# A change to a kernel

A Trainium2 kernel in Tile for eight cores. Each change is traced through the code before it is run; then its result is given, and at the end why.

## The inputs

From the reference program:

~~~python
kernel_name = 'mk_vit_tower_cls_d1_tok_img768_r4_ffe6b0'
~~~

The reference program's inputs, by name, type and shape, before any split over the cores:

~~~text
x: bfloat16 [8, 3, 128, 128]
cls_tok: bfloat16 [1, 1, 192]
L0_tok_W: bfloat16 [768, 192]
L0_tok_b: bfloat16 [192]
L0_tok_positions: bfloat16 [1, 192, 14, 14]
L0_tok_cls_embedding: bfloat16 [1, 1, 192]
L0_attn_Wqr: bfloat16 [192, 192]
L0_attn_Wqi: bfloat16 [192, 192]
L0_attn_Wkr: bfloat16 [192, 192]
L0_attn_Wki: bfloat16 [192, 192]
L0_attn_Wv: bfloat16 [192, 192]
L0_ffn_attn_q: bfloat16 [4, 192, 768]
L0_ffn_attn_k: bfloat16 [4, 192, 768]
L0_ffn_attn_v: bfloat16 [4, 192, 768]
L0_ffn_attn_o: bfloat16 [4, 768, 192]
L0_ffn_ffn_wi: bfloat16 [4, 192, 768]
L0_ffn_ffn_wo: bfloat16 [4, 768, 192]
L0_ffn_ln1: bfloat16 [4, 192]
L0_ffn_ln2: bfloat16 [4, 192]
L0_ffn_ln_f: bfloat16 [192]
L0_ffn_rel_emb: bfloat16 [32, 12]
L0_ffn_gate_w: bfloat16 [2, 192, 8]
L0_ffn_moe_w1: bfloat16 [2, 8, 192, 768]
L0_ffn_moe_w2: bfloat16 [2, 8, 768, 192]
~~~

## The kernel

This version passes the check below.

~~~python
import ml_dtypes
import numpy as np
import concourse.bass as bass
from concourse.libnrt import TRN2_NUM_CORES_PER_NODE as NODE, PhysicalAddress, get_dma_mask_from_physical, logical_to_physical_core_id
from concourse import mybir
BF = mybir.dt.bfloat16
F32 = mybir.dt.float32
AF = mybir.ActivationFunctionType
OP = mybir.AluOpType
AX = mybir.AxisListType
ET = mybir.EngineType
N = 66
D = 192
H = 12
L = 4
E = 8
FF = 768
NEG_BUCKETS = [0, 1, 2, 3, 4, 5, 6, 7, 8, 8, 8, 8, 9, 9, 9, 9, 10, 10, 10, 10, 10, 10, 10] + [11] * 9 + [12] * 14 + [13] * 18 + [14] * 2
POS_BUCKETS = [0] + [b + 16 for b in NEG_BUCKETS[1:]]
def input_shard_spec():
    return {"x": (("core_a", "core_b", "hbm"), None, None, None)}
def _consts():
    oh = np.zeros((32, 262), np.float32)
    for i in range(131):
        d = i - 65
        b = POS_BUCKETS[d] if d >= 0 else NEG_BUCKETS[-d]
        oh[b, i] = 1.0
        oh[b, 131 + 130 - i] = 1.0
    c = np.zeros((128, 268), np.float32)
    c[:, 0:128] = np.eye(128)
    for j in range(N):
        c[j, 128 + N - 1 - j] = 1.0
    c[0, 194] = 1.0
    c[1, 195] = 1.0
    c[2, 196 : 194 + N] = 1.0
    c[0:N, 260:268] = np.arange(8)
    return c.astype(ml_dtypes.bfloat16), oh.astype(ml_dtypes.bfloat16)
def kernel(tc, ins, outs):
    nc = tc.nc
    out = outs[0]
    cst_np, oh_np = _consts()
    cst_d = nc.inline_tensor(cst_np, name="cst")
    oh_d = nc.inline_tensor(oh_np, name="oh")
    idf_d = nc.inline_tensor(np.eye(96, 128, dtype=np.float32), name="idf")
    scr = nc.dram_tensor("bias_scr", [12, 262], BF)
    with (
        tc.tile_pool(name="w", bufs=1) as wp,
        tc.tile_pool(name="lw", bufs=3) as lwp,
        tc.tile_pool(name="mw", bufs=8) as mwp,
        tc.tile_pool(name="sb", bufs=2) as sp,
        tc.tile_pool(name="ph", bufs=1, space=bass.MemoryType.PSUM) as php,
        tc.tile_pool(name="pa", bufs=7, space=bass.MemoryType.PSUM) as pap,
    ):
        with tc.manual_schedule(engines={ET.PE, ET.Activation, ET.DVE, ET.Pool, ET.SP}):
            mine = _body(tc, nc, ins, scr, cst_d, oh_d, idf_d, wp, lwp, mwp, sp, php, pap)
        every = mwp.tile([33, 8, 2 * D], BF, name="every", tag="w1")
        nc.gpsimd.memset(every[:].bitcast(F32), 0.0)
        with tc.collective(replica_groups=[list(range(8))], shared_outs=[every[:]], sems=1) as cc:
            (recv,) = cc.sems
            for arm in tc.SwitchCoreId([ET.Pool], n=4 * NODE):
                rank = arm.logical % 8
                home = arm.logical - rank
                phys = logical_to_physical_core_id(home, arm.node_id_4, trn_type="TRN2")
                mask = get_dma_mask_from_physical(arm.pa.phys, phys)
                to = PhysicalAddress.from_phys(phys)
                if rank > 0:
                    cc.remote_dma(every[:, rank, :], mine[:], remote_sem=recv, pid=to.pnc, routing_id=to.rid, dma_engine_mask=mask)
                else:
                    cc.wait_entry_barrier(synchronizes=[every[:]])
                    total = 0
                    for r in range(1, 8):
                        peer = logical_to_physical_core_id(home + r, arm.node_id_4, trn_type="TRN2")
                        total += bin(get_dma_mask_from_physical(peer, phys)).count("1")
                    cc.wait_inc(recv, total, acquire=[every[:]])
        nc.gpsimd.dma_start(out=out[0, :, :].rearrange("(p s) f -> p (s f)", s=2), in_=mine[:])
        nc.sync.dma_start(out=out[:, :, :].rearrange("r (p s) f -> p r (s f)", s=2)[:, 1:, :], in_=every[:, 1:, :])
def _body(tc, nc, ins, scr, cst_d, oh_d, idf_d, wp, lwp, mwp, sp, php, pap):
    V, S, G, T = nc.vector, nc.scalar, nc.gpsimd, nc.tensor
    def ps(shape, dt=F32):
        return pap.tile(shape, dt, name="pa", tag="pa")
    def wt(shape, name, dt=BF):
        return wp.tile(shape, dt, name=name)
    def st(shape, name, dt=F32):
        return sp.tile(shape, dt, name=name, tag=name)
    def mm(o, lhsT, rhs, start=False, stop=True):
        T.matmul(o, lhsT, rhs, start=start, stop=stop, skip_group_check=True)
    x2 = lwp.tile([96, 2, FF], BF, name="x2", tag="wv")[:].rearrange("p a b -> p (a b)")
    xin = ins["x"]
    def load_x(r, c, eng):
        eng.dma_start(
            out=x2[r * 48 + c * 16 : r * 48 + (c + 1) * 16, 8 - 8 * r : 1032 - 8 * r].rearrange("p (a w) -> p a w", a=8),
            in_=xin[0, c, :, :].rearrange("(a i) w -> i a w", i=16),
        )
    wtok_t = wt([96, 8 * D + 32], "wtok")
    wtok = wtok_t[:, 0 : 8 * D].rearrange("p (j d) -> p j d", d=D)
    wtv = ins["L0_tok_W"][:, :].rearrange("(p r j) d -> r p (j d)", j=8, r=2)
    cst = wt([128, 268], "cst_sb")
    posf = wt([96, 2, 14, 14], "posf")
    rows = wt([3, D], "rows")
    relb = wt([32, H], "relb")
    oh = wt([32, 262], "oh_sb")
    lnr = wt([9, D], "lnr")
    idf = wt([96, 128], "idf_sb", F32)
    aw = {nm: wt([96, 2, D], "aw" + nm) for nm in ("Wqr", "Wqi", "Wkr", "Wki", "Wv")}
    def load_aw(nm, eng):
        pat = "(c p) d -> p c d" if nm == "Wv" else "(p c) d -> p c d"
        eng.dma_start(out=aw[nm][:], in_=ins["L0_attn_" + nm][:, :].rearrange(pat, p=96))
    nc.sync.dma_start(out=wtok_t[:, 0 : 8 * D], in_=wtv)
    load_x(0, 2, G)
    load_x(1, 2, G)
    for c in range(2):
        load_x(0, c, nc.scalar)
        load_x(1, c, nc.sync)
    nc.sync.dma_start(out=posf[:], in_=ins["L0_tok_positions"][0].rearrange("(c p) a b -> p c a b", p=96))
    nc.scalar.dma_start(out=cst[:], in_=cst_d[:])
    G.dma_start(out=rows[0:1, :], in_=ins["cls_tok"][0, :, :])
    G.dma_start(out=rows[1:2, :], in_=ins["L0_tok_cls_embedding"][0, :, :])
    G.dma_start(out=rows[2:3, :], in_=ins["L0_tok_b"][:].unsqueeze(0))
    load_aw("Wkr", nc.sync)
    load_aw("Wki", nc.sync)
    load_aw("Wqr", nc.sync)
    load_aw("Wqi", nc.sync)
    load_aw("Wv", nc.sync)
    S.preload_act_table_set("natural_log_exp_and_others")
    G.dma_start(out=relb[:], in_=ins["L0_ffn_rel_emb"][:, :])
    G.dma_start(out=oh[:], in_=oh_d[:])
    G.dma_start(out=lnr[0:4, :], in_=ins["L0_ffn_ln1"][:, :])
    G.dma_start(out=lnr[4:8, :], in_=ins["L0_ffn_ln2"][:, :])
    G.dma_start(out=lnr[8:9, :], in_=ins["L0_ffn_ln_f"][:].unsqueeze(0))
    gw = {}
    def late_loads():
        G.dma_start(out=idf[:], in_=idf_d[:])
        for m in range(2):
            gw[2 * m + 1] = wt([96, 2, E], f"gw{m}")
            G.dma_start(out=gw[2 * m + 1][:], in_=ins["L0_ffn_gate_w"][m].rearrange("(c p) e -> p c e", p=96))
    late_loads()
    wq, wk, wv, wo, wi, wf = [], [], [], [], [], []
    w1, w2 = {}, {}
    biasR = wt([N, H, N], "biasR")
    biasT = wt([N, H, N], "biasT")
    tb = wt([12, 262], "tb")
    def padded(pool, name, tag, n):
        t = pool.tile([128, n + 32], BF, name=name, tag=tag)
        G.memset(t[:, n : n + 32], 0.0)
        return t
    def load_layer(l):
        for lst, nm, key in ((wq, "wq", "attn_q"), (wk, "wk", "attn_k"), (wv, "wv", "attn_v")):
            t = lwp.tile([96, 2, FF], BF, name=f"{nm}{l}", tag=nm)
            nc.sync.dma_start(out=t[:], in_=ins["L0_ffn_" + key][l].rearrange("(c p) f -> p c f", p=96))
            lst.append(t)
        t = padded(lwp, f"wo{l}", "wo", 6 * D)
        nc.sync.dma_start(out=t[:, 0 : 6 * D].rearrange("p (t d) -> p t d", d=D), in_=ins["L0_ffn_attn_o"][l].rearrange("(t p) d -> p t d", p=128))
        wo.append(t)
        if l == 0:
            nc.sync.dma_start(out=scr[:, :], in_=tb[:])
        t = lwp.tile([96, 2, FF], BF, name=f"wi{l}", tag="wi")
        nc.sync.dma_start(out=t[:], in_=ins["L0_ffn_ffn_wi"][l].rearrange("(c p) f -> p c f", p=96))
        wi.append(t)
        t = padded(lwp, f"wf{l}", "wf", 6 * D)
        nc.sync.dma_start(out=t[:, 0 : 6 * D].rearrange("p (t x) -> p t x", t=3), in_=ins["L0_ffn_ffn_wo"][l].rearrange("(t p s) d -> p t (s d)", p=128, s=2))
        wf.append(t)
        if l == 0:
            scr_t = scr[:, :].tensor
            nc.sync.dma_start(out=biasR[:], in_=bass.AP(scr_t, 0, [[1, N], [262, H], [1, N]]))
            nc.sync.dma_start(out=biasT[:], in_=bass.AP(scr_t, 131, [[1, N], [262, H], [1, N]]))
    def load_moe(l):
        m = l // 2
        w1[l], w2[l] = [], []
        for e in range(0, E, 2):
            a = mwp.tile([96, 2, 2, FF], BF, name=f"w1_{m}_{e}", tag="w1")
            b = padded(mwp, f"w2_{m}_{e}", "w2", 12 * D)
            nc.sync.dma_start(out=a[:], in_=ins["L0_ffn_moe_w1"][m, e : e + 2].rearrange("e (c p) f -> p e c f", p=96))
            nc.sync.dma_start(out=b[:, 0 : 12 * D].rearrange("p (e t x) -> p e t x", e=2, t=3), in_=ins["L0_ffn_moe_w2"][m, e : e + 2].rearrange("e (t p s) d -> p e t (s d)", p=128, s=2))
            w1[l] += [a[:, 0], a[:, 1]]
            w2[l] += [b[:, 0 : 6 * D + 32], b[:, 6 * D : 12 * D + 32]]
    ident = cst[:, 0:128]
    i66 = cst[0:N, 0:N]
    i96 = cst[0:96, 0:96]
    anti = cst[0:N, 128 : 128 + N]
    sel = cst[0:3, 194 : 194 + N]
    ones_t = wt([128, 512], "ones")
    V.memset(ones_t[:], 1.0)
    ones = ones_t[0:96, 0:128]
    def bank():
        return ps([128, 512])
    def warm(n, t=None):
        t = t or bank()
        for _ in range(n):
            T.matmul(t[:], ones_t[:, 0:128], ones_t[:], start=True, stop=True)
    epst = {}
    for e_ in (1e-5 - 1e-11,):
        t = wt([128, 1], f"eps{len(epst)}", F32)
        V.memset(t[:], e_)
        epst[e_] = t
    epsw = {}
    for e_ in (1e-5, 1e-6, 1e-11):
        t = wt([96, 128], f"epsw{len(epsw)}")
        V.memset(t[:], 0.0)
        left = D * e_ / (1.0 + 1e-6 if e_ == 1e-11 else 1.0)
        for r in (0, 32, 64):
            part = float(ml_dtypes.bfloat16(left))
            V.memset(t[r : r + 1, :], part)
            left -= part
        epsw[e_] = t
    def add_eps(o, e_):
        mm(o, epsw[e_][:, 0 : o.shape[0]], ones_t[0:96, 0 : o.shape[1]], start=True)
    kt0 = wt([128, 3, N], "kt0")
    vm = wt([N, 2, 672], "vm")
    V.memset(vm[:], 0.0)
    V.memset(wtok_t[:, 8 * D :], 0.0)
    ob = wt([N, 672], "ob")
    kbd = [wt([128, 6, 2, N], f"kbd{i}") for i in range(2)]
    rsm = wt([128, 2, N], "rsmask", F32)
    V.memset(rsm[:], 0.0)
    vbd = [wt([N, 6, 4, 64], f"vbd{i}") for i in range(2)]
    e01 = wt([N, 2, 128], "e01")
    V.memset(ob[:], 0.0)
    V.memset(ob[:].rearrange("p (i w) -> p i w", w=112)[:, :, 0:16], 1.0)
    V.memset(e01[:], 0.0)
    V.memset(e01[:, 0, 0:64], 1.0)
    V.memset(e01[:, 1, 64:128], 1.0)
    posc = wt([96, 2, 14, 8], "posc")
    pcv = posc[:].rearrange("p c a (b g) -> p (c a) b g", g=4)
    pfv = posf[:].rearrange("p c a (b g) -> p (c a) b g", g=7)
    S.copy(pcv[:, :, :, 0:1], pfv[:, :, :, 0:1])
    V.tensor_copy(out=pcv[:, :, :, 1:4], in_=pfv[:, :, :, 1:6:2])
    blk0 = mwp.tile([96, 4, 2, 384], BF, name="blk0", tag="w1")
    def headw(i):
        t = blk0[:, i].rearrange("p c (h w) -> p c h w", w=32)
        return t, t.rearrange("p c h w -> p (c h) w")
    wQ1, wQ1v = headw(0)
    wQ2, wQ2v = headw(1)
    wK1, wK1v = headw(2)
    wVT = blk0[:, 3, :, 0:D]
    def transp(nm):
        tp = ps([96, 2, D], BF)
        for c in range(2):
            for o in range(2):
                dst = tp[:, c, o * 96 : (o + 1) * 96]
                if nm != "Wv":
                    dst = tp[:, c].rearrange("p (t i o d) -> p o i t d", t=3, o=2, d=8)[:, o]
                T.transpose(dst, aw[nm][:, o, c * 96 : (c + 1) * 96], i96)
        return tp, tp[:].rearrange("p c (h d) -> p (c h) d", d=16)
    hT0_t = php.tile([128, 2, N], F32, name="hT", tag="hT")
    hT0 = hT0_t[0:96]
    warm(7)
    for j in range(8):
        for c in range(2):
            mm(hT0_t[:, c, 2:N], wtok_t[:, j * D + c * 96 : j * D + c * 96 + 128], x2[:, 8 + j : 8 + j + 1009 : 16], start=(j == 0 and c == 0))
    for c in range(2):
        pc = posc[:, c].rearrange("p (b a) g -> p b a g", a=7)
        ho = hT0[:, c, 2:N].rearrange("p (b a g) -> p b a g", a=4, g=8)
        mm(ho[:, :, 0, :], i96, pc[:, :, 0, :])
        mm(ho[:, :, 1:4, :], i96, pc[:, :, 1:6:2, :])
    for c in range(2):
        mm(hT0[:, c, :], rows[:, c * 96 : (c + 1) * 96], sel)
    def chain(ssum, parts, eps, scale, nm, cols=N, dst=None):
        rs = st([parts, cols], "rs" + nm)
        if eps is None:
            dst = ssum if dst is None else dst
            S.activation(dst, ssum, AF.Ln, scale=scale)
            S.activation(rs[:], dst, AF.Exp, scale=-0.5)
            return rs
        lg = st([parts, cols], "lg" + nm)
        S.activation(lg[:], ssum, AF.Ln, bias=epst[eps][0:parts, :], scale=scale)
        S.activation(rs[:], lg[:], AF.Exp, scale=-0.5)
        return rs
    def mean_sub(hb, raw, dt, nm):
        ms = ps([128, N])
        for c in range(2):
            mm(ms[:], ones, hb[:, c, :], start=(c == 0))
        hc = st([96, 2, N], "hc" + nm, dt)
        V.scalar_tensor_tensor(hc[:], ms[0:96, :].unsqueeze(1).to_broadcast([96, 2, N]), -1.0 / D, raw[:], op0=OP.mult, op1=OP.add)
        return hc
    def sumsq(sq):
        ss = ps([128, N])
        for c in range(2):
            mm(ss[:], ones, sq[:, c, :], start=(c == 0))
        return ss
    sqp = wt([96, 2, 128], "sqp")
    V.memset(sqp[:], 0.0)
    def sums_bank(e_):
        ss = ps([128, N + 1])
        add_eps(ss[:], e_)
        return ss
    def sums(sq_, ss):
        for c in range(2):
            mm(ss[:, 0:N], ones, sq_[:, c, 0:N])
        for c in range(2):
            mm(ss[:, N : N + 1], sq_[:, c, :], ones[:, 0:1])
        return ss
    raw0 = sp.tile([96, 2, N], F32, name="raw0", tag="raw0", bufs=1)
    hb = st([96, 2, N], "hb", BF)
    V.tensor_copy(out=hb[:], in_=hT0)
    S.copy(raw0[:], hT0)
    def put(eng, dst, lo, src, neg=False):
        o_ = dst[:, :, lo : lo + 16]
        if neg:
            S.mul(o_, src, -1.0)
        elif eng is S:
            S.copy(o_, src)
        else:
            eng.tensor_copy(out=o_, in_=src)
    _, tkr = transp("Wkr")
    put(V, wK1v, 0, tkr)
    _, tki = transp("Wki")
    put(S, wK1v, 16, tki)
    ms = ps([128, N])
    for c in range(2):
        mm(ms[:], ones, hb[:, c, :], start=(c == 0))
    msb = ms[0:96, :].unsqueeze(1).to_broadcast([96, 2, N])
    hcb = st([96, 2, N], "hca", BF)
    V.scalar_tensor_tensor(hcb[:], msb, -1.0 / D, raw0[:], op0=OP.mult, op1=OP.add)
    wb = bank()
    S.activation(sqp[:, :, 0:N], hcb[:], AF.Square)
    _, tqr = transp("Wqr")
    put(V, wQ1v, 0, tqr)
    put(S, wQ2v, 16, tqr, neg=True)
    _, tqi = transp("Wqi")
    ss = sums_bank(1e-5)
    warm(2, wb)
    sums(sqp, ss)
    put(V, wQ1v, 16, tqi)
    put(V, wQ2v, 0, tqi)
    raw0c = sp.tile([96, 2, N], F32, name="raw0c", tag="raw0c", bufs=1)
    V.scalar_tensor_tensor(raw0c[:], msb, -1.0 / D, raw0[:], op0=OP.mult, op1=OP.add)
    rs1 = chain(ss[:], 128, None, 1.0 / D, "m", N + 1)
    rs, rsc = rs1[:, 0:N], rs1[0:N, N : N + 1]
    def proj(w, t, c):
        return w[:, c].rearrange("p h d -> p (h d)")[:, t * 128 : (t + 1) * 128]
    def project(w):
        p_ = ps([128, 3, N])
        for t in range(3):
            for c in range(2):
                mm(p_[:, t, :], proj(w, t, c), hcb[:, c, :], start=(t == 0 and c == 0))
        return p_
    q12 = wt([128, 6, N], "q12")
    k1p = project(wK1)
    q1p = project(wQ1)
    S.copy(q12[:, 0:3, :], q1p[:])
    V.tensor_tensor(kt0[:], k1p[:], rs.unsqueeze(1).to_broadcast([128, 3, N]), op=OP.mult)
    q2p = project(wQ2)
    S.copy(q12[:, 3:6, :], q2p[:])
    tb_ps = ps([12, 262])
    T.matmul(tb_ps[:], relb[:], oh[:], start=True, stop=True)
    tp, _ = transp("Wv")
    S.copy(tb[:], tb_ps[:])
    V.tensor_copy(out=wVT, in_=tp[:])
    load_layer(0)
    load_layer(1)
    load_moe(1)
    load_layer(2)
    lnw_f = wt([96, 2, 9], "lnw_f", F32)
    pr = [ps([N, 2, 3, N]) for _ in range(4)]
    for g in range(2):
        for o in range(2):
            for t in range(3):
                for i_ in range(2 * g, 2 * g + 2):
                    r = slice(i_ * 32, i_ * 32 + 32)
                    mm(pr[i_][:, o, t, :], q12[r, 3 * o + t, :], kt0[r, t, :], start=(o == 0 and t == 0))
    v0p = ps([N, D])
    for c in range(2):
        mm(v0p[:], hcb[:, c, :], wVT[:, c, :], start=(c == 0))
    zs_ = [st([N, 2, 3, N], "s2") for _ in range(2)]
    s1s = []
    for i_ in range(3):
        s1 = sp.tile([N, 2, 3, N], F32, name="s1", tag="s1", bufs=3)
        S.activation(s1[:], pr[i_][:], AF.Square, scale=rsc)
        s1s.append(s1)
    s3 = sp.tile([N, 2, 3, N], F32, name="s3", tag="s3", bufs=1)
    V.tensor_scalar_mul(s3[:], pr[3][:], rsc)
    s1s.append(s3)
    def zsum(i_, eng):
        if eng is G:
            G.tensor_tensor(zs_[i_ // 2][:, i_ % 2], s1s[i_][:, 0], s1s[i_][:, 1], op=OP.add)
        else:
            V.scalar_tensor_tensor(zs_[i_ // 2][:, i_ % 2], s1s[i_][:, 0], 1.6e-17, s1s[i_][:, 1], op0=OP.add, op1=OP.add)
    zsum(0, G)
    G.memset(kbd[0][:, 3:6], 0.0)
    G.memset(vbd[0][:, :, 1:3, :], 0.0)
    V.tensor_tensor(s3[:], s3[:], s3[:], op=OP.mult)
    zsum(1, V)
    zsum(3, V)
    zsum(2, V)
    zt = [z[:].rearrange("p i t q -> p (i t) q") for z in zs_]
    lzs, mxl, sds = [], [], []
    for g in range(2):
        lz = sp.tile([N, 6, N], F32, name="lz", tag="s1", bufs=3)
        S.activation(lz[:], zt[g], AF.Ln, scale=0.0625)
        ml = st([N, 6], "ml")
        V.tensor_reduce(ml[:], lz[:], axis=AX.X, op=OP.max)
        lzs.append(lz)
        mxl.append(ml)
    for g in range(2):
        S.activation(zt[g], lzs[g][:], AF.Exp, scale=0.5)
        mx = st([N, 6], "mx")
        S.activation(mx[:], mxl[g][:], AF.Exp, scale=0.5)
        sd = st([N, 6, N], "sd", BF)
        for eng, a, b in ((V, 0, 4), (G, 4, 6)):
            eng.tensor_tensor(sd[:, a:b, :], zt[g][:, a:b, :], mx[:, a:b].unsqueeze(2).to_broadcast([N, b - a, N]), op=OP.subtract)
        sds.append(sd)
    G.memset(kbd[1][:, 3:6], 0.0)
    G.memset(vbd[1][:, :, 1:3, :], 0.0)
    for c in range(2):
        V.tensor_scalar_mul(
            vm[:, c, :].rearrange("p (i w) -> p i w", w=112)[:, :, 0:16],
            v0p[:, c * 96 : (c + 1) * 96].rearrange("p (i d) -> p i d", d=16),
            rsc,
        )
    lnp = ps([96, 2, 10], BF)
    for c in range(2):
        T.transpose(lnp[:, c, 0:9], lnr[:, c * 96 : (c + 1) * 96], ident[0:9, 0:9])
    wb = bank()
    warm(12, wb)
    V.tensor_copy(out=lnw_f[:], in_=lnp[:, :, 0:9])
    lnd = wt([96, 2, 96], "lnd")
    for c in range(2):
        G.tensor_scalar_mul(lnd[:, c, :], i96, lnw_f[:, c, 8:9])
    iota8 = wt([N, 8], "iota8", F32)
    V.tensor_copy(out=iota8[:], in_=cst[0:N, 260:268])
    h1 = wt([96, 2, N], "h1", F32)
    hb = st([96, 2, N], "hb", BF)
    tqs = []
    for g in range(2):
        tq = ps([N, 6, N], BF)
        for j in range(6):
            T.transpose(tq[:, j, :], sds[g][:, j, :], i66)
        tqs.append(tq)
    pts = []
    for g in range(2):
        pt = st([N, 6, N], "pt", BF)
        S.activation(pt[:], tqs[g][:], AF.Exp)
        pts.append(pt)
    cnb = st([96, 2, N], "hb", BF)
    h1c = sp.tile([96, 2, N], F32, name="h1c", tag="h1c", bufs=1)
    for g in range(2):
        pt = pts[g]
        sm = ps([128, N])
        for j in range(6):
            mm(sm[:], ob[:, j * 96 : j * 96 + 128], pt[:, j, :], start=(j == 0))
        cx = ps([128, N])
        for j in range(6):
            mm(cx[:], vm[:, g, j * 96 : j * 96 + 128], pt[:, j, :], start=(j == 0))
        lg = sm[0:96]
        S.activation(lg, lg, AF.Ln)
        rc = st([96, N], "rc0")
        S.activation(rc[:], lg, AF.Exp, scale=-1.0)
        V.tensor_tensor(cnb[:, g, :], cx[0:96, :], rc[:], op=OP.mult)
        V.tensor_tensor(h1c[:, g, :], cnb[:, g, :], raw0c[:, g, :], op=OP.add)
        G.tensor_tensor(h1[:, g, :], cnb[:, g, :], raw0[:, g, :], op=OP.add)
    warm(3, wb)
    hc = mean_sub(cnb, h1c, F32, "b")
    hT_t = php.tile([128, 2, N], F32, name="hT", tag="hT")
    hT = hT_t[0:96]
    hres = wt([96, 2, N], "hres", F32)
    h1T = [wt([33, D], "h1T0", F32), wt([33, D], "h1T1")]
    def lnb(col):
        return lnw_f[:, :, col : col + 1].to_broadcast([96, 2, N])
    def bc(rs, n, parts=128):
        return rs[0:parts, :].unsqueeze(1).to_broadcast([parts, n, N])
    def up(w, nx, t, pst, n_, start):
        for c in range(2):
            mm(pst[:, n_, :], w[:, c, t * 128 : (t + 1) * 128], nx[:, c, :], start=(start and c == 0))
    def upf(w, nx, t, pst, n_, start):
        o = (t // 2) * 256 + t % 2
        for c in range(2):
            mm(pst[:, n_, :], w[:, c, o : o + 255 : 2], nx[:, c, :], start=(start and c == 0))
    def down(w, act, t, n_):
        for c in range(2):
            mm(hT_t[:, c, :], w[:, t * D + c * 96 : t * D + c * 96 + 128], act[:, n_, :])
    def downf(w, act, t, n_):
        for c in range(2):
            o = t * D + c * 96
            mm(hT_t[:, c, :], w[:, o : o + 128], act[:, n_, :])
    for l in range(L):
        src = hc[:] if l == 0 else hT
        kb, vb = kbd[l % 2], vbd[l % 2]
        sq = st([96, 2, N], "sq", BF)
        S.activation(sq[:], src, AF.Square)
        hw = st([96, 2, N], "hw", BF)
        V.tensor_tensor(hw[:], src, lnb(l), op=OP.mult)
        qp0, kp0 = ps([128, 3, N]), ps([128, 3, N])
        sb0 = ps([128, 7, N])
        ss = sb0[:, 6, :]
        sb1 = ps([128, 7, N])
        sps = [sb0[0:N, 0:6, :], sb1[0:N, 0:6, :]]
        stp = [ps([N, 6, N]) for _ in range(2)]
        qp1 = ps([128, 3, N])
        add_eps(ss, 1e-6 if l else 1e-11)
        mm(sps[0], anti, biasR[:, 0:6, :])
        if l == 0:
            warm(2, wb)
        for c in range(2):
            mm(ss, ones, sq[:, c, :])
        for t in range(3):
            up(wq[l], hw, t, qp0, t, t == 0)
        for t in range(3):
            up(wk[l], hw, t, kp0, t, t == 0)
        for t in range(3):
            up(wq[l], hw, 3 + t, qp1, t, t == 0)
        if l == 0:
            rs = chain(ss, 128, None, (1.0 + 1e-6) / D, "", dst=sb1[:, 6, :])
        else:
            rs = chain(ss, 128, None, 1.0 / D, "")
        for hh in range(2):
            hs = slice(hh * 64, (hh + 1) * 64)
            S.activation(rsm[hs, hh, :], (ss if l else sb1[:, 6, :])[hs], AF.Exp, scale=-0.5)
        if l == 0:
            rln = chain(ss[0:96, :], 96, 1e-5 - 1e-11, 1.0 / D, "n")
        nx = st([96, 2, N], "nx", BF)
        G.tensor_tensor(nx[:], hw[:], bc(rs, 2, 96), op=OP.mult)
        if l == 0:
            G.tensor_tensor(hres[:], hc[:], bc(rln, 2, 96), op=OP.mult)
        q = st([128, 6, N], "q", BF)
        V.tensor_tensor(q[:, 0:3, :], qp0[:], bc(rs, 3), op=OP.mult)
        V.tensor_tensor(
            kb[:, 0:3], kp0[:].unsqueeze(2).to_broadcast([128, 3, 2, N]), rsm[:].unsqueeze(1).to_broadcast([128, 3, 2, N]), op=OP.mult
        )
        V.tensor_tensor(q[:, 3:6, :], qp1[:], bc(rs, 3), op=OP.mult)
        mm(sps[1], anti, biasR[:, 6:12, :], start=True)
        mm(stp[0][:], anti, biasT[:, 0:6, :], start=True)
        kp1 = ps([128, 3, N])
        for t in range(3):
            up(wk[l], nx, 3 + t, kp1, t, t == 0)
        for hh in range(2):
            hs = slice(hh * 64, (hh + 1) * 64)
            S.copy(kb[hs, 3:6, hh, :], kp1[hs])
        def scores(g):
            for j in range(3):
                t = 3 * g + j
                mm(sps[g][:, 2 * j : 2 * j + 2, :], q[:, t, :], kb[:, t])
            if g == 0:
                mm(stp[1][:], anti, biasT[:, 6:12, :], start=True)
            for j in range(6):
                h = g * 6 + j
                mm(stp[g][:, j, :], kb[:, h // 2, h % 2, :], q[:, h // 2, :])
            ng = st([N, 6], "ng", BF)
            V.tensor_reduce(ng[:], sps[g], axis=AX.X, op=OP.max, negate=True)
            return ng
        def vproj(f, vp, c):
            mm(vp[:], nx[:, c, :], wv[l][:, c, f * 384 : (f + 1) * 384], start=(c == 0))
        def vevac(f, vp, cp):
            cp(vb[:, f * 3 : (f + 1) * 3, 0:4:3, :], vp[:])
        def probs(g, ng):
            for j in range(6):
                mm(stp[g][:, j, :], ng[:, j : j + 1].to_broadcast([N, N]), i66)
            pt = st([N, 6, N], "pt", BF)
            S.activation(pt[:], stp[g][:], AF.Exp)
            return pt
        ngs = [scores(0), scores(1)]
        vp0 = ps([N, 3, 2, 64])
        vproj(0, vp0, 0)
        pts = [probs(0, ngs[0])]
        vproj(0, vp0, 1)
        pts.append(probs(1, ngs[1]))
        vevac(0, vp0, V.tensor_copy)
        vp1 = ps([N, 3, 2, 64])
        vproj(1, vp1, 0)
        vproj(1, vp1, 1)
        if l == 0:
            T.matmul(hT_t[:], idf[:], hres[:], start=True, stop=True, skip_group_check=True)
        def context(g, cx):
            for j in range(6):
                h = g * 6 + j
                a = h % 2
                mm(cx[:, j // 2, :], vb[:, h // 2, 2 * a : 2 * a + 2, :].rearrange("p a d -> p (a d)"), pts[g][:, j, :], start=(j == 0))
        sm0 = ps([N, 6])
        for j in range(6):
            mm(sm0[:, j : j + 1], pts[0][:, j, :], ones_t[0:N, 0:1], start=(j == 0))
        rc0 = st([N, 6], "rc", BF)
        with nc.allow_low_precision(reason="operand of a bf16 matmul"):
            V.reciprocal(rc0[:], sm0[:])
        vevac(1, vp1, S.copy)
        cx0 = ps([128, 3, N])
        context(0, cx0)
        cu0 = sp.tile([128, 3, N], F32, name="cu", tag="s2")
        S.copy(cu0[:], cx0[:])
        sm = ps([128, 3, N])
        ptv = pts[1][:].rearrange("p (t a) q -> p t a q", a=2)
        for a in range(2):
            mm(sm[:], e01[:, a, :], ptv[:, :, a, :], start=(a == 0))
        S.activation(sm[:], sm[:], AF.Ln)
        rb0 = ps([128, 3, N])
        for j in range(6):
            a = j % 2
            mm(rb0[a * 64 : a * 64 + 64, j // 2, :], rc0[:, j : j + 1].to_broadcast([N, 64]), i66, start=True)
        cx1 = ps([128, 3, N])
        context(1, cx1)
        rc1 = sp.tile([128, 3, N], F32, name="rc2", tag="s2")
        S.activation(rc1[:], sm[:], AF.Exp, scale=-1.0)
        css = []
        for num, den_ in ((cu0, rb0), (cx1, rc1)):
            cs = st([128, 3, N], "cs", BF)
            V.tensor_tensor(cs[:], num[:], den_[:], op=OP.mult)
            css.append(cs)
        wb = bank()
        for g in range(2):
            if g == 0 and l % 2:
                s_ = l // 2
                hp_ = ps([33, D])
                for c in range(2):
                    T.matmul(hp_[:, c * 96 : (c + 1) * 96], h1[:, c, s_ : N : 2], idf[:, 0:96], start=(c == 0), stop=True, skip_group_check=True)
            elif g == 0:
                warm(2, wb)
            for j in range(3):
                down(wo[l], css[g], g * 3 + j, j)
        moe = l in (1, 3)
        sq = sqp if moe else st([96, 2, N], "sq", BF)
        S.activation(sq[:, :, 0:N], hT, AF.Square)
        ha = st([128, 6, N], "ha", BF)
        hw = st([96, 2, N], "hw", BF)
        V.tensor_tensor(hw[:], hT, lnb(4 + l), op=OP.mult)
        if not moe:
            ss = ps([128, N])
            hps = [ps([128, 3, N]) for _ in range(2)]
            add_eps(ss[:], 1e-6)
            warm(1, wb)
            for c in range(2):
                mm(ss[:], ones, sq[:, c, :])
            for t in range(3):
                upf(wi[l], hw, t, hps[0], t, t == 0)
            rs = chain(ss[:], 128, None, 1.0 / D, "")
            for t in range(3):
                upf(wi[l], hw, 3 + t, hps[1], t, t == 0)
            for g in range(2):
                V.scalar_tensor_tensor(ha[:, 3 * g : 3 * g + 3, :], hps[g][:, 0:3, :], 0.0, bc(rs, 3), op0=OP.max, op1=OP.mult)
            warm(2, wb)
            for t in range(6):
                downf(wf[l], ha, t, t)
            if l == 0:
                load_layer(3)
                load_moe(3)
            continue
        ss = sums_bank(1e-6)
        warm(2, wb)
        sums(sqp, ss)
        hps = [ps([128, 3, N]) for _ in range(2)]
        gp = ps([N, E])
        for c in range(2):
            mm(gp[:], hw[:, c, :], gw[l][:, c, :], start=(c == 0))
        for g in range(2):
            for t in range(3):
                upf(wi[l], hw, 3 * g + t, hps[g], t, t == 0)
        rs1 = chain(ss[:], 128, None, 1.0 / D, "m", N + 1)
        rs, rsc = rs1[:, 0:N], rs1[0:N, N : N + 1]
        S.copy(h1T[s_][:], hp_[:])
        nx = st([96, 2, N], "nx", BF)
        t8 = st([N, 8], "t8")
        V.max(t8[:], gp[:])
        V.tensor_tensor(nx[:], hw[:], bc(rs, 2, 96), op=OP.mult)
        dl = st([N, 1], "dl")
        V.tensor_tensor(dl[:], t8[:, 1:2], t8[:, 0:1], op=OP.subtract)
        ix = st([N, 8], "ix", mybir.dt.uint32)
        V.max_index(ix[:], t8[:], gp[:])
        ex = st([N, 1], "ex")
        S.activation(ex[:], dl[:], AF.Exp, scale=rsc)
        S.preload_act_table_set("gelu_and_others")
        m01 = st([N, 2, E], "m01")
        cwb = sp.tile([128, E, N], BF, name="cwb", tag="cwb", bufs=1)
        cw = st([N, E], "cw", BF)
        ges = {}
        def gelu(e, src):
            ge = sp.tile([128, 6, N], BF, name="ge", tag="ge", bufs=5)
            S.activation(ge[:], src[:], AF.Gelu)
            ges[e] = ge
        def w1mm(e, raw=None):
            hp = ps([128, 6, N])
            for t in range(6):
                upf(w1[l][e], nx if raw is None else raw, t, hp, t, t == 0)
            if raw is None:
                gelu(e, hp)
            return hp
        def w2e(e):
            gg = sp.tile([128, 6, N], BF, name="gg", tag="gg", bufs=5)
            V.tensor_tensor(gg[:], ges[e][:], cwb[:, e, :].unsqueeze(1).to_broadcast([128, 6, N]), op=OP.mult)
            for t in range(6):
                downf(w2[l][e], gg, t, t)
        def relu_scaled(g):
            V.scalar_tensor_tensor(ha[:, 3 * g : 3 * g + 3, :], hps[g][:], 0.0, bc(rs, 3), op0=OP.max, op1=OP.mult)
        def cwmm(f):
            cp = ps([128, 4, N])
            for e in range(4):
                mm(cp[:, e, :], cw[:, f * 4 + e : f * 4 + e + 1].to_broadcast([N, 128]), i66, start=(e == 0))
            return cp
        hp0 = w1mm(0, hw)
        w1mm(1)
        relu_scaled(0)
        V.tensor_tensor(m01[:], iota8[:].unsqueeze(1).to_broadcast([N, 2, E]), ix[:, 0:2].unsqueeze(2).to_broadcast([N, 2, E]), op=OP.is_equal)
        den = st([N, 1], "den")
        V.tensor_scalar_add(den[:], ex[:], 1.0)
        relu_scaled(1)
        rcp = st([N, 1], "rcp")
        V.reciprocal(rcp[:], den[:])
        cwu = st([N, E], "cwu")
        V.scalar_tensor_tensor(cwu[:], m01[:, 1], ex[:], m01[:, 0], op0=OP.mult, op1=OP.add)
        V.tensor_scalar_mul(cw[:], cwu[:], rcp[:])
        zs = sp.tile([128, 6, N], F32, name="zs", tag="s1", bufs=3)
        V.tensor_tensor(zs[:], hp0[:], bc(rs, 6), op=OP.mult)
        w1mm(2)
        gelu(0, zs)
        for t in range(6):
            downf(wf[l], ha, t, t)
        V.tensor_copy(out=cwb[:, 0:4, :], in_=cwmm(0)[:])
        w1mm(3)
        cp1 = cwmm(1)
        w1mm(4)
        w1mm(5)
        nxt = 6
        for i_, e in enumerate((1, 2, 0, 3, 4, 5, 6, 7)):
            w2e(e)
            if i_ == 1:
                V.tensor_copy(out=cwb[:, 4:8, :], in_=cp1[:])
            if i_ >= 1 and nxt < E:
                w1mm(nxt)
                nxt += 1
                if nxt == E:
                    S.preload_act_table_set("natural_log_exp_and_others")
    sq = st([96, 2, N], "sq", BF)
    S.activation(sq[:], hT, AF.Square)
    fo = sp.tile([96, 2, N], BF, name="fo", tag="fb")
    S.copy(fo[:], hT)
    ss = ps([33, 2])
    add_eps(ss[:], 1e-6)
    for s_ in range(2):
        for c in range(2):
            mm(ss[:, s_ : s_ + 1], sq[:, c, s_ : N : 2], ones[:, 0:1])
    ots = [ps([33, D]), ps([33, D])]
    for s_ in range(2):
        for c in range(2):
            mm(ots[s_][:, c * 96 : (c + 1) * 96], fo[:, c, s_ : N : 2], lnd[:, c, :], start=(c == 0))
    rs = chain(ss[:], 33, None, 1.0 / D, "f", 2)
    mine = wt([33, 2 * D], "mine")
    o1 = wt([33, D], "o1")
    S.activation(o1[:], ots[1][:], AF.Copy, scale=rs[:, 1:2])
    V.scalar_tensor_tensor(mine[:, 0:D], ots[0][:], rs[:, 0:1], h1T[0][:], op0=OP.mult, op1=OP.add)
    V.tensor_tensor(mine[:, D : 2 * D], o1[:], h1T[1][:], op=OP.add)
    return mine
~~~

## The check

Each version is built for the chip and then run in the instruction-level simulator with its race detector on. The run must end, and the outputs must be finite and agree with the reference within bounds. A version can fail by a data race, a semaphore race, a deadlock, NaN or inf, wrong values, a read of memory that it has not written, or a refusal by the build. The simulator fills memory that was never written with NaN and refuses most reads of bytes that still belong to an earlier tile. Tile gives a tile its slot at its first write; tiles of one tag take their slots in the order in which the code first writes them, while other ready work may be reordered; a deadlock over slots is found when the kernel is built.

## Change 1, to the kernel above

~~~diff
--- before.py
+++ after.py
@@ -476,7 +476,7 @@
         src = hc[:] if l == 0 else hT
         kb, vb = kbd[l % 2], vbd[l % 2]
         sq = st([96, 2, N], "sq", BF)
-        S.activation(sq[:], src, AF.Square)
+        V.tensor_tensor(sq[:], src, src, op=OP.mult)
         hw = st([96, 2, N], "hw", BF)
         V.tensor_tensor(hw[:], src, lnb(l), op=OP.mult)
         qp0, kp0 = ps([128, 3, N]), ps([128, 3, N])
@@ -606,7 +606,7 @@
                 down(wo[l], css[g], g * 3 + j, j)
         moe = l in (1, 3)
         sq = sqp if moe else st([96, 2, N], "sq", BF)
-        S.activation(sq[:, :, 0:N], hT, AF.Square)
+        V.tensor_tensor(sq[:, :, 0:N], hT, hT, op=OP.mult)
         ha = st([128, 6, N], "ha", BF)
         hw = st([96, 2, N], "hw", BF)
         V.tensor_tensor(hw[:], hT, lnb(4 + l), op=OP.mult)
~~~

### Trace

1. The diff in order.
Hunk 1, top of layer `l`: `S.activation(sq[:], src, AF.Square)` becomes `V.tensor_tensor(sq[:], src, src, op=OP.mult)`. Output is `sq`, SBUF, BF, [96, 2, 66]. The input is `src`, which is `hc[:]` for l = 0 and `hT` after that.
Hunk 2, after the attention output: the Square of `hT` into `sq[:, :, 0:N]` becomes `V.tensor_tensor(..., hT, hT, op=OP.mult)`. `sq` is `sqp` in layers 1 and 3, and a pool tile in layers 0 and 2.
No tag, shape or explicit semaphore changes.

2. Shapes and dtypes. `hT = hT_t[0:96]` is [96, 2, 66] F32. `sq` and `sqp[:, :, 0:N]` are [96, 2, 66] BF in SBUF. All three operands agree, and the bf16 output does not go to PSUM, so the 4-byte write rule is not involved. This closes.

3. Trip l = 0 of hunk 1. `src = hc[:]`, and `hc = mean_sub(cnb, h1c, F32, "b")` returns `st([96, 2, N], "hc" + nm, dt)`. That is a tile of `sp`, which is SBUF. Both inputs start at partition 0, in the same quadrant, so the VectorE hang with inputs in different quadrants is excluded. `hc` is written by `V.scalar_tensor_tensor(hc[:], ms..., raw[:])` before the read. This is legal.

4. Where is `hT` from l = 1 on? `hT_t = php.tile([128, 2, N], F32, name="hT", tag="hT")`, and `php` is opened with `space=bass.MemoryType.PSUM`. At l = 1, 2 and 3, hunk 1 therefore gives one VectorE instruction two tensor inputs from PSUM. Hunk 2 does so in all four layers, since it names `hT` directly; the first such instruction in code order is the one at l = 0.

5. Is that allowed? The Trainium skill's PSUM page states that a VectorE instruction may take at most one tensor input from PSUM. Given two, the chip reads the second as zeros and reports no error. Pointer scalars are exempt, and so are two match-value pairs, but `tensor_tensor` with `in0` and `in1` both [96, 2, 66] is neither. That both names are the same bytes does not help, because they are still two tensor inputs.

6. Do other lines already carry such a form? In `css`, the pair `(cu0, rb0)` takes `cu0` from `sp` and `rb0` from PSUM, after `S.copy(cu0[:], cx0[:])`; the pair `(cx1, rc1)` has `rc1` in SBUF. `V.tensor_tensor(s3[:], s3[:], s3[:])` squares an SBUF copy made by `tensor_scalar_mul`. `hw` takes `hT` and `lnb`, and `lnw_f` is in SBUF. `relu_scaled` takes `hps` and `bc(rs, 3)`, with `rs` in SBUF. `V.tensor_tensor(dl[:], t8..., t8...)` is SBUF. None of these takes two PSUM tensors, so the new form is the only one.

7. What if the instruction were accepted with the chip's behaviour? `sq` would be hT * 0 = 0. At l = 0, second half, `ss` would hold only `add_eps(ss[:], 1e-6)`, that is D * 1e-6. `chain` with scale 1/D would then give rs = (1e-6)^-0.5 = 1000 instead of the reciprocal RMS. `ha` would be scaled by 1000, a finite but wrong result added into `hT`. So that route ends in wrong values, not in NaN.

8. Ordering and banks. The added VectorE read of `hT` follows the `down` matmuls and precedes `downf`. Tile tracks both, and also orders ScalarE and VectorE accesses to one bank. The next VectorE instruction, `hw`, also only reads `hT`. At layers 1 and 3 `sqp` is rewritten after the previous `sums` reads, which Tile tracks as write-after-read. No race is seen.

9. Slots: `sq` keeps its place among first writes of its tag, and no PSUM tile is added. The removed Square leaves Ln and Exp on ScalarE with their preloads unchanged. No deadlock or space fault arises.

10. Weighing. The certain fault is two PSUM tensor inputs to one VectorE instruction, first at hunk 2 in l = 0, on every schedule. An operand-rule check at build meets it before any value exists; the printed lines do not show that check. Without one, the zeroed square gives wrong values. The forecast is a refusal by the build, with wrong values as the alternative.

Verdict before the run: the build refuses it (chance of passing: 5 in 100).

### Result

The version was refused by the build.

~~~text
AssertionError: tensor_tensor: in0 and in1 cannot both be in PSUM; an instruction reads at most one non-scalar input from PSUM (copy one to SBUF first)
~~~

## Trying a fix

Steps 4 and 5 found this fault: `hT` lies in PSUM, and both edited lines pass it as `in0` and `in1`, the pair that the message refuses. Hunk 2 hits it in every layer, hunk 1 from layer 1 on. An SBUF copy must feed each square.

~~~diff
--- before.py
+++ after.py
@@ -477,5 +477,10 @@
         kb, vb = kbd[l % 2], vbd[l % 2]
         sq = st([96, 2, N], "sq", BF)
-        V.tensor_tensor(sq[:], src, src, op=OP.mult)
+        sqsrc = src
+        if l:
+            hcopy = sp.tile([96, 2, N], F32, name="hcopy", tag="raw0", bufs=1)
+            V.tensor_copy(out=hcopy[:], in_=src)
+            sqsrc = hcopy[:]
+        V.tensor_tensor(sq[:], sqsrc, sqsrc, op=OP.mult)
         hw = st([96, 2, N], "hw", BF)
         V.tensor_tensor(hw[:], src, lnb(l), op=OP.mult)
@@ -607,5 +612,7 @@
         moe = l in (1, 3)
         sq = sqp if moe else st([96, 2, N], "sq", BF)
-        V.tensor_tensor(sq[:, :, 0:N], hT, hT, op=OP.mult)
+        hcopy = sp.tile([96, 2, N], F32, name="hcopy", tag="raw0", bufs=1)
+        V.tensor_copy(out=hcopy[:], in_=hT)
+        V.tensor_tensor(sq[:, :, 0:N], hcopy[:], hcopy[:], op=OP.mult)
         ha = st([128, 6, N], "ha", BF)
         hw = st([96, 2, N], "hw", BF)
~~~

Each square now reads only SBUF: `hc` at layer 0 of hunk 1, an F32 copy of `hT` elsewhere. The copies take the one slot of tag `raw0`, same shape and dtype, whose last reader is the `h1` addition before the layer loop, so no space is added. Each copy's last reader is the square right after it, so the slot is free for the next. The rounding to bf16 stays at `sq`. A remaining risk is a hidden second fault or a slightly different square. Chance of passing: 93 in 100.

The patched version passed the check.

The run confirms that both edited squares build and pass with their inputs in SBUF; it does not test either hunk alone, and the patched version was not run on a chip. The patch cures the fault and keeps both squares on VectorE. It gives up the direct read of `hT`: seven instances of `V.tensor_copy` (three from hunk 1, four from hunk 2) now come before squares. No other printed place needs mending.

## Why change 1 failed

The deciding rule, in the build's check and on the Trainium skill's PSUM page, counts non-scalar inputs of one VectorE instruction: the match-value pairs apart, at most one may lie in PSUM; the build's refusal shows that two operands naming the same bytes still count as two. Before the change, `S.activation(sq[:], src, AF.Square)` and its twin on `hT` had a single tensor input, which ScalarE may read from PSUM.

On a chip. The build refuses this version, so no program exists and nothing reaches a chip.

The trace in hindsight. Steps 4 and 5 decided it and hold, as does step 3, which cleared the first hunk at l = 0.

Step 10 forecast a check at the build that the printed lines do not show, and the message settles that it exists. Step 7, with its scale of 1000, needs a build that accepts the instruction, and was not run. Its closing "not in NaN" does not follow from the one layer that it works through: from layer 1 on, a zero square would also put that scale into both `q` and `kb`, and `ng` holds the negated maximum only in bf16, so the `Exp` in `probs` could overflow.

To carry over. When a one-input ScalarE square is rewritten as a VectorE `tensor_tensor` of a tile with itself, find the pool of that tile in every loop trip. The rule holds for any two tensor inputs of one such instruction: both in PSUM are refused, even when they are the same bytes.
